# Post-norm transformer layer: rotary grouped-query attention and gated feed-forward

A Trainium2 kernel in raw Bass, and a series of changes to it. Each change is traced through the code, then its result is given.

The kernel projects the input to queries, keys and values, applies rotary embedding, runs softmax attention per key/value group, and follows with an output projection, a normalisation, a gated feed-forward block and a second normalisation. Python `Queue` objects collect the instructions of each engine, and every `do` with a `Count` returns a semaphore point that `wait` can name on another queue. Attention runs in 256 units: `scores` writes one of three `PS2` banks, `Exp` moves it to a slot of `Pb`, and `weigh` accumulates into `PV`, while generators and callbacks spread projections, maxima and loads between the units. Near the end `low_bits` computes `flag` from the low halves of the weight words, and each engine loads it to choose the `exact` or the `full` instruction list. Semaphore waits alone order the engines and the copies.

## The inputs

The reference program's inputs, by name, type and shape:

~~~text
L0_attn_x: float32 [2, 1024, 512]
L0_attn_Wq: float32 [512, 512]
L0_attn_bq: float32 [512]
L0_attn_Wk: float32 [128, 512]
L0_attn_bk: float32 [128]
L0_attn_Wv: float32 [128, 512]
L0_attn_bv: float32 [128]
L0_attn_Wo: float32 [512, 512]
L0_attn_bo: float32 [512]
L0_ffn_gate_w: float32 [1408, 512]
L0_ffn_up_w: float32 [1408, 512]
L0_ffn_down_w: float32 [512, 1408]
L0_ffn_gate_s: float32 [1408]
L0_ffn_up_s: float32 [1408]
L0_ffn_down_s: float32 [512]
~~~

## The kernel

This version passes the check below. Parts that the changes do not touch are left out, as marked.

~~~python
from contextlib import ExitStack
import numpy as np
import concourse.bass as bass
import concourse.mybir as mybir
F32 = mybir.dt.float32
F32R = mybir.dt.float32r
BF16 = mybir.dt.bfloat16
ALU = mybir.AluOpType
ACT = mybir.ActivationFunctionType
AX = mybir.AxisListType
B, T, D = 2, 1024, 512
NKV, HD, F = 8, 16, 1408
KT = D // 128
FI = F // 128
NG = B * NKV
LEAD = 4
NP_ = 8
QPART = (0, 1, 0)
KPART = (0, 0, 1)
NC_ = 16 * len(KPART)
class Count:
    def __init__(self, sem):
        self.sem, self.v = sem, 0
    def add(self, n=1):
        self.v += n
        return (self, self.v)
    def now(self):
        return (self, self.v)
class Queue:
    def __init__(self):
        self.items, self.seen = [], {}
        self.exact, self.full = None, None
    def wait(self, *points):
        for c, v in points:
            if v > self.seen.get(c, 0):
                self.seen[c] = v
                self.items.append(lambda e, c=c, v=v: e.wait_ge(c.sem, v))
    def do(self, fn, c=None, n=1):
        if c is None:
            self.items.append(fn)
            return None
        self.items.append(lambda e: fn(e).then_inc(c.sem, n))
        return c.add(n)
    def run(self, e, flag):
        for f in self.items:
            f(e)
        low_bits = e.value_load(flag)
        with e.If(low_bits < 1):
            for f in self.exact:
                f(e)
        with e.Else():
            for f in self.full:
                f(e)
def post_ln_layer(nc, xT_d, x_d, wqk_d, wv_d, bqk_d, bv_d, wo_d, bo_d, wf_d, gs_d, us_d, ds_d,
                  cos_d, sin_d, id_d, sw_d, sel_d, out_d):
    mscr = nc.dram_tensor("mscr", [2, 2, 4, 512], F32, kind="Internal").ap()
    pscr = nc.dram_tensor("pscr", [2 * 5, 2, 128, 1024], F32, kind="Internal").ap()
    vscr = nc.dram_tensor("vscr", [8, 256, 1024], F32, kind="Internal").ap()
    rscr = nc.dram_tensor("rscr", [8, 8, 1024], F32, kind="Internal").ap()
    with ExitStack() as ctx:
        def sb(name, shape, dt=F32):
            return ctx.enter_context(nc.sbuf_tensor(name, shape, dt))
        counts = []
        def count(name):
            counts.append(Count(ctx.enter_context(nc.semaphore(name))))
            return counts[-1]
        wo = sb("wo", [128, KT, 512])
        x1a = sb("x1a", [128, 8, 512])
        x1b = sb("x1b", [128, 8, 512])
        ds = sb("ds", [128, 512])
        bv = sb("bv", [128, 128])
        bqk = sb("bqk", [128, 5])
        gs = sb("gs", [128, FI])
        us = sb("us", [128, FI])
        ident = sb("ident", [128, 128])
        half = sb("half", [128, 8])
        st = sb("st", [128, 4, 6])
        mv = sb("mv", [128, 4, 2])
        ve = sb("ve", [128, 2, 4])
        nmx = sb("nmx", [128, 2, 16])
        msp = sb("msp", [128, 32], F32R)
        mrow = sb("mrow", [128, 2, 32])
        dn = sb("dn", [128, 64])
        rn = sb("rn", [128, 64])
        lowb = sb("lowb", [128, 1])
        ones = sb("ones", [128, 1])
        flag = sb("flag", [1, 8], mybir.dt.int32)
        base_a = nc.sbuf_base
        A = sb("A", [128, 17152])
        wqk = A[:, 0:2560].rearrange("p (m k c) -> p m k c", m=5, k=KT)
        wv = A[:, 2560:3072].rearrange("p (k c) -> p k c", k=KT)
        xT = A[:, 3072:7168].rearrange("p (h k t) -> p h k t", h=2, k=KT)
        cosT = A[:, 7168:8192]
        sinT = A[:, 8192:9216]
        qraw = [A[:, 9216 + 1024 * i:10240 + 1024 * i] for i in range(2)]
        qrots = [A[:, 11264 + 1024 * i:12288 + 1024 * i] for i in range(2)]
        bo = A[:, 13312:13824]
        swap = A[:, 13824:13952]
        sel_in = A[:, 13952:14720]
        rcos = [A[:, 15488 + 512 * i:16000 + 512 * i] for i in range(3)]
        wf = A[:, 0:16896].rearrange("p (i j c) -> p i j c", i=FI, j=3)
        NB_ = 9216 + 512 * NP_ + 2208 + 1024 + 6144 + 1024
        base = nc.sbuf_base
        Bn = sb("Bn", [128, NB_])
        def at(name, off, shape, dt=F32):
            return nc.alloc_sbuf_tensor_at(name, shape, dt, offset=base + off)
        sel = at("sel", base_a - base + 4 * 14720, [128, 6, 128], F32R)
        hi_r = [at(f"hi_r{i}", base_a - base + 4 * (11264 + 1024 * i), [128, 1024], F32R) for i in range(2)]
        lo_r = [at(f"lo_r{i}", base_a - base + 4 * (9216 + 1024 * i), [128, 1024], F32R) for i in range(2)]
        o = 0
        Qt, Kt = [], []
        for i in range(3):
            Qt.append(at(f"Qt{i}", 4 * o, [128, 2, 1024], F32R))
            Kt.append(at(f"Kt{i}", 4 * o + 8192, [128, 1024], F32R))
            o += 3072
        Pb = [Bn[:, o + 512 * i:o + 512 * i + 512] for i in range(NP_)]
        o += 512 * NP_
        Vflat = Bn[:, o:o + 2208]
        Vp = Bn[:, o:o + 2176].rearrange("p (b t v c) -> p b t v c", b=B, t=8, v=NKV)
        vo = o
        o += 2208
        pvs = [Bn[:, o + 512 * i:o + 512 * i + 512] for i in range(2)]
        o += 1024
        AT = [Bn[:, o + 1024 * i:o + 1024 * i + 1024] for i in range(6)]
        o += 6144
        RB = Bn[:, o:o + 1024]
        o += 1024
        assert o == NB_
        PSA = ctx.enter_context(nc.psum_tensor("PSA", [128, 4, 512], F32))
        PS2 = ctx.enter_context(nc.psum_tensor("PS2", [128, 3, 512], F32))
        PV = ctx.enter_context(nc.psum_tensor("PV", [128, 512], F32))
        sp, pe, act, dve, pool = (Queue() for _ in range(5))
        def load(dst, src, name, q=sp):
            c = count(name)
            return q.do(lambda e: e.dma_start(dst, src), c, 16)
# ... lines 136 to 148 left out
        for m in (1, 2, 3):
            r_wqk[m] = load(wqk[:, m], wqk_d[:, m], f"l_wq{m}")
        r_id = load(ident[:, :], id_d, "l_id2")
        r_late = {}
        def load_late(*names):
            where = {"wo": (wo[:, :, :], wo_d), "bo": (bo, bo_d), "ds": (ds[:, :], ds_d), "gs": (gs[:, :], gs_d),
                     "us": (us[:, :], us_d)}
            for nm in names:
                r_late[nm] = load(*where[nm], f"l_{nm}")
        def load_x(b, part):
            t = slice(2 * part, 2 * part + 2)
            r_late[f"x{b}{part}"] = load(x1[b][:, t, :], x_d[b][:, t, :], f"l_x{b}{part}")
        x1 = [x1a[:, :, :], x1b[:, :, :]]
        c_cst = count("c_cst")
        dve.do(lambda e: e.memset(Vflat, 1.0), c_cst)
        for i in range(3):
            for p in (32, 96):
                dve.do(lambda e, i=i, p=p: e.memset(Kt[i][p:p + 18, :].bitcast(F32), 1.0), c_cst)
        dve.do(lambda e: e.memset(ones[:, :], 1.0), c_cst)
        r_cst = dve.do(lambda e: e.memset(half[:, :], -0.5), c_cst)
        r_v1 = (c_cst, 1)
        c_xb = count("c_xb")
        r_xb = []
        def add_bo(b):
            pool.wait(r_late["bo"])
            for t in range(8):
                pool.wait(r_late[f"x{b}{t // 2}"])
                v = pool.do(lambda e, t=t: e.tensor_tensor(x1[b][:, t, :], x1[b][:, t, :], bo, ALU.add), c_xb)
            r_xb.append(v)
        c_fill = count("c_fill")
        c_rel = [count("c_rel0"), count("c_rel1")]
        ring = [1]
        def slot():
            s = 1 - ring[0]
            ring[0] = s
            pe.wait(c_rel[s].now())
            return s, PSA[:, 2 * s:2 * s + 2, :]
        c_ev = count("c_ev")
        c_rot = [count(f"c_rot{i}") for i in range(2)]
        c_rp = count("c_rp")
        c_hm = count("c_hm")
        c_rpp = count("c_rpp")
        c_rep = [count(f"c_rep{i}") for i in range(3)]
        c_v = count("c_v")
        qn = [0]
        free_raw = [(), ()]
        c_parts = [count(f"c_parts{i}") for i in range(2)]
        r_parts = {}
        last_xT = {}
        def product(ps, b, m, h, k, c):
            pe.wait(r_wqk[m], r_xT[b][h])
            last_xT[b] = pe.do(lambda e: e.matmul(ps, wqk[:, m, k, :], xT[:, h, k, :], start=(k == 0), stop=(k == KT - 1)),
                               c)
            return last_xT[b]
        free2 = [(), (), (), ()]
        s2n = [0]
        def bank2(i):
            return PS2[:, i, :] if i < 3 else PV[:, :]
        def next_banks():
            return s2n[0] % 3, (s2n[0] + 2) % 3
        def project(b, m, banks=None):
            fine = banks is not None
            banks = banks or next_banks()
            i = qn[0] % 2
            qn[0] += 1
            raw, qrot = qraw[i], qrots[i]
            for h in range(2):
                ps = bank2(banks[h])
                pe.wait(*free2[banks[h]])
                for k in range(KT):
                    r = product(ps, b, m, h, k, c_fill if k == KT - 1 else None)
                    if fine and (h, k) != (1, KT - 1):
                        if k == KT - 1:
                            evacuate_raw(m, raw, h, ps, r, i, banks)
                        yield
                r_ev = evacuate_raw(m, raw, h, ps, r, i, banks) if h == 1 or not fine else None
            sp.wait(r_ev)
            sp.do(lambda e: e.dma_start(qrot[0:64, :], raw[64:128, :]), c_rot[i], 16)
            r_rot = sp.do(lambda e: e.dma_start(qrot[64:128, :], raw[0:64, :]), c_rot[i], 16)
            if fine:
                yield
                pool.wait(r_turn[max(r_turn)])
            pool.wait(r_ev, r_rot, r_cos, r_sin)
            pool.do(lambda e: e.tensor_tensor(raw, raw, cosT, ALU.mult), c_rpp)
            r = pool.do(lambda e: e.tensor_tensor(qrot, qrot, sinT, ALU.mult), c_rpp)
            pool.wait(r)
            r = pool.do(lambda e: e.tensor_tensor(raw, raw, qrot, ALU.add), c_rpp)
            yield
            act.wait(r)
            r = act.do(lambda e: e.copy(qrot.bitcast(F32R), raw), c_hm)
            pool.wait(r)
            r = pool.do(lambda e: e.tensor_tensor(raw, raw, qrot, ALU.subtract), c_rpp)
            yield
            sp.wait(r)
            write_parts(b, m, i, qrots[i], qraw[i])
        def evacuate_raw(m, raw, h, ps, r, i, banks):
            act.wait(r, r_bqk, *free_raw[i])
            r = act.do(lambda e: e.activation(raw[:, 512 * h:512 * h + 512], ps, ACT.Identity, bias=bqk[:, m:m + 1]), c_ev)
            free2[banks[h]] = (r,)
            return r
        def write_parts(b, m, i, *parts):
            for a, part in enumerate(parts):
                r_parts[b, m] = sp.do(lambda e, a=a, part=part: e.dma_start(pscr[5 * b + m, a], part), c_parts[i], 16)
            free_raw[i] = (r_parts[b, m],)
        c_swp = count("c_swp")
        c_cs = count("c_cs")
        c_lo = count("c_lo")
        def cols_of(i, h):
            return [x[:, 512 * h:512 * h + 512] for x in (qraw[i], qrots[i], cosT, sinT)]
        def swap_pairs(i, h, bank, r_ev):
            raw = cols_of(i, h)[0]
            pe.wait(r_ev, r_swap)
            return pe.do(lambda e: e.matmul(bank, swap, raw, start=True, stop=True), c_swp)
        def cosines(i, h, dst, r_ev):
            raw, _, cos, _ = cols_of(i, h)
            pool.wait(r_ev, r_cos)
            return pool.do(lambda e: e.tensor_tensor(dst, raw, cos, ALU.mult), c_cs)
        def sines(i, h, bank, rc, r_sw, r_c):
            raw, qrot, _, sin = cols_of(i, h)
            dve.wait(r_sw, r_sin)
            r_free = dve.do(lambda e: e.tensor_tensor(qrot, bank, sin, ALU.mult), c_rp)
            dve.wait(r_free, r_c)
            return r_free, dve.do(lambda e: e.tensor_tensor(raw, rc, qrot, ALU.add), c_rp)
        def split(i, h, r, q, c):
            raw = cols_of(i, h)[0]
            act.wait(r)
            hi, lo = (x[i][:, 512 * h:512 * h + 512] for x in (hi_r, lo_r))
            r = act.do(lambda e: e.copy(hi, raw), c_hm)
            q.wait(r)
            return q.do(lambda e: e.tensor_tensor(lo, raw, hi.bitcast(F32), ALU.subtract), c)
        c_sel = count("c_sel")
        c_pick = [count(f"c_pick{i}") for i in range(2)]
        def pick(i, h, m0, bank, r):
            pe.wait(r, r_selr)
            for j, x in enumerate((hi_r, lo_r)):
                v = pe.do(lambda e, j=j, x=x: e.matmul(bank, sel[:, m0 + j, :], x[i][:, 512 * h:512 * h + 512],
                                                       start=(j == 0), stop=(j == 1)), c_sel if j else None)
            return v
        def place(q, dst, src, r):
            q.wait(r)
            if q is act:
                return q.do(lambda e: e.copy(dst, src), c_pick[0])
            return q.do(lambda e: e.tensor_copy(dst, src), c_pick[1])
        def values(b, banks=None):
            fine = banks is not None
            banks = banks or next_banks()
            pe.wait(r_wv)
            for t in range(8):
                h = t // 4
                pe.wait(r_xT[b][h], *free2[banks[h]])
                for k in range(KT):
                    r = pe.do(lambda e, t=t, k=k, ps=bank2(banks[h]): e.matmul(
# ... lines 301 to 319 left out
        r_rep = {}
        def gather(n):
            b, kv = divmod(n, NKV)
            i = n % 3
            if n >= 3:
                sp.wait(r_s2last[n - 3])
            sp.wait(r_parts[b, 4])
            h0 = 4 * (kv % 2)
            ks = pscr[5 * b + 4].rearrange("a (r h) t -> a r h t", h=8)[:, :, kv, :]
            qs = pscr[5 * b + kv // 2].rearrange("a (r h) t -> a r h t", h=8)
            for p in (0, 64):
                for j in range(3):
                    sp.do(lambda e, p=p, j=j: e.dma_start(
                        Kt[i][p + 16 * j:p + 16 * j + 16, :].bitcast(F32), ks[KPART[j]]), c_rep[i], 16)
            sp.wait(r_parts[b, kv // 2])
            for p in (0, 64):
                h = h0 + p // 32
                for j in range(3):
                    v = sp.do(lambda e, p=p, h=h, j=j: e.dma_start(
                        Qt[i][p + 16 * j:p + 16 * j + 16, :, :].bitcast(F32), qs[QPART[j], :, h:h + 2, :]),
                        c_rep[i], 16)
            r_rep[n, 0] = r_rep[n, 1] = (v,)
# ... lines 342 to 345 left out
        def maxima(n, g, qt):
# ... lines 347 to 349 left out
            for h in range(2):
                p = 64 * (g // 2)
                r = pe.do(lambda e, h=h, p=p: e.matmul(
                    ps[:, h, :], Qt[i][p:p + NC_, g % 2, 128 * qt:128 * qt + 128],
                    Kt[i][p:p + NC_, 512 * h:512 * h + 512], start=True, stop=True),
                          c_fill if h == 1 else None)
                if h == 0:
                    yield
            dve.wait(r)
            hh = 2 * n + qt // 4
            if hh >= 2:
                dve.wait(r_msp[hh - 2])
            c0 = 4 * g + qt % 4
            r_mxs[hh, s] = dve.do(lambda e: e.tensor_reduce(nmx[:, hh % 2, c0:c0 + 1], ps, AX.XY, ALU.max,
                                                            negate=True), c_rel[s])
        r_mxs = {}
        r_msp = {}
        def turn_max(hh):
            n, qh = divmod(hh, 2)
            i, top = n % 3, nmx[:, hh % 2, :]
            dve.wait(r_mxs[hh, 0], r_mxs[hh, 1])
            if hh >= 1:
                dve.wait(r_turn[hh - 1])
            r = dve.do(lambda e: e.tensor_copy(msp[:, 0:16], top), c_ms)
            dve.wait(r)
# ... lines 375 to 377 left out
            if hh >= 2:
                dve.wait(r_mw[hh - 2])
            r_turn[hh] = dve.do(lambda e: e.transpose(mrow[:, hh % 2, :], msp[:, :].bitcast(F32)), c_ms)
            sp.wait(r_turn[hh])
            if hh >= 2:
                sp.wait(r_mr[hh - 2])
# ... lines 384 to 386 left out
            for p in (0, 64):
                r_mr[hh] = sp.do(lambda e, p=p: e.dma_start(
                    Qt[i][p + NC_:p + NC_ + 2, :, 512 * qh:512 * qh + 512].bitcast(F32),
                    mscr[hh % 2, :, p // 32:p // 32 + 2]), c_mr[i], 16)
        r_turn = {}
        r_mw = {}
        c_s2 = count("c_s2")
        c_exp = count("c_exp")
        c_pv = count("c_pv")
        c_pve = count("c_pve")
        r_exp = {}
        r_pv = {}
        r_pve = {}
        c_num = [count(f"c_num{i}") for i in range(2)]
        c_dr = count("c_dr")
        c_rc = count("c_rc")
        c_rw = count("c_rw")
        c_rb = count("c_rb")
        c_at = count("c_at")
        r_at = {}
        r_num = {}
        r_pj = {}
        r_den = {}
        def scores(n, qh, kt, g):
            i = n % 3
            c = s2n[0]
            s2n[0] += 1
            pe.wait(*free2[c % 3])
            pe.wait(r_mr[2 * n + qh], *r_rep[n, qh])
            rows = slice(64 * (g // 2), 64 * (g // 2) + NC_ + 2)
            r = pe.do(lambda e: e.matmul(PS2[:, c % 3, :], Kt[i][rows, 128 * kt:128 * kt + 128],
                                         Qt[i][rows, g % 2, 512 * qh:512 * qh + 512], start=True, stop=True), c_s2)
            r_s2last[n] = r
            act.wait(r)
            if c >= NP_:
                act.wait(r_pv[(c - NP_) // 4])
            r_exp[c] = act.do(lambda e: e.activation(Pb[c % NP_], PS2[:, c % 3, :], ACT.Exp, scale=0.25), c_exp)
            free2[c % 3] = (r_exp[c],)
        def weigh(u):
            n, w = divmod(u, 16)
            qh, kt = divmod(w, 8)
            b, kv = divmod(n, NKV)
            if kt == 0:
                pe.wait(r_vp[b], *(free2[3] if u == 0 else ()))
                if u >= 8:
                    pe.wait(r_pve[2 * n + qh - 1])
            for g in range(4):
                c = 4 * u + g
                pe.wait(r_exp[c])
                r = pe.do(lambda e, g=g, c=c: e.matmul(
                    PV[32 * g:32 * g + 32, :],
                    Bn[:, vo + ((b * 8 + kt) * NKV + kv) * 17:vo + ((b * 8 + kt) * NKV + kv) * 17 + 32],
                    Pb[c % NP_], start=(kt == 0), stop=(kt == 7), tile_position=(0, 32 * g)),
                    c_pv if g == 3 else None)
            r_pv[u] = r
            if kt == 7:
                finish(n, qh, r)
        def finish(n, qh, r):
            b, kv = divmod(n, NKV)
            h = 2 * n + qh
            kc = b * 4 + kv // 2
            act.wait(r)
# ... lines 449 to 451 left out
            sp.wait(r_pve[h])
            rows = slice(128 * (kv % 2), 128 * (kv % 2) + 128)
            v = sp.do(lambda e: e.dma_start(vscr[kc, rows, 512 * qh:512 * qh + 512], pvs[h % 2]), c_num[h % 2], 16)
            r_num[h] = (v,)
            if kv % 2 == 1 and qh == 1:
                if kc < 7:
                    regroup(kc)
        def regroup(kc):
            sp.wait(*r_num[4 * kc + 2], *r_num[4 * kc + 3])
            if kc >= 1:
                sp.wait(r_recip[kc - 1])
            src = vscr[kc].rearrange("(h r) t -> h r t", r=32)
            r = sp.do(lambda e: e.dma_start(dn[:, :], src[:, 16, :].rearrange("h (a c) -> h a c", c=64)), c_dr, 16)
            dve_later.append((kc, r))
            if kc >= 6:
                sp.wait(r_pj[0])
            r_nr[kc] = sp.do(lambda e: e.dma_start(AT[kc % 6], src[:, 0:16, :]), c_nr[kc % 2], 16)
# ... lines 469 to 473 left out
        def reciprocals():
            while dve_later:
# ... lines 476 to 486 left out
                r = sp.do(lambda e: e.dma_start(
                    RB, rscr[kc].rearrange("(h o) t -> h o t", o=1).to_broadcast([8, 16, 1024])), c_rb, 16)
                at = AT[kc % 6]
                pool.wait(r, r_nr[kc])
                r_at[kc] = pool.do(lambda e: e.tensor_tensor(at, at, RB, ALU.mult), c_at)
        c_y = count("c_y")
        c_st = count("c_st")
        c_ve = count("c_ve")
        c_x1 = count("c_x1")
        r_x1 = {}
        def normalise(dst, src, r_src, done, then):
            n = len(src)
            dve.wait(*r_src, *last_ln)
# ... lines 500 to 516 left out
        def out_project(b, t2):
            pe.wait(r_late["wo"])
            if b == 0:
                banks = next_banks()
# ... lines 521 to 525 left out
            for j in range(2):
                t = 2 * t2 + j
                if b == 0:
                    pe.wait(*free2[banks[j]])
                for k in range(KT):
                    kc = 4 * b + k
# ... lines 532 to 544 left out
        def whole(*gens):
            for g in gens:
                for _ in g:
                    pass
        def spread(gen, n, w, gaps):
            blocks.setdefault((n, w), []).append(gen)
            u = 16 * n + w
            for gap in gaps:
                u += gap
                background.setdefault(divmod(u, 16), []).append(lambda: next(gen, None))
        blocks, before = {}, {}
        cur = [0]
        background = {}
        def put(n, w, f):
            background.setdefault((n, w), []).append(f)
        pe.wait(r_v1)
# ... lines 561 to 565 left out
        def fill(i, h, *ks):
            m = (4, 0)[i]
            for k in ks:
                r = product(banks[i][:, h, :], 0, m, h, k, c_fill if k == KT - 1 else None)
            return r
        def evacuate(i, h, r):
            act.wait(r, r_bqk)
            raw = cols_of(i, h)[0]
            return act.do(lambda e: e.activation(raw, banks[i][:, h, :], ACT.Identity,
                                                 bias=bqk[:, (4, 0)[i]:(4, 0)[i] + 1]), c_ev)
        def place_k(h, r):
            v = []
            for p, q in ((0, act), (64, dve)):
                v.append(place(q, Kt[0][p:p + NC_, 512 * h:512 * h + 512], banks[0][p:p + NC_, h, :], r))
            return v
# ... lines 581 to 609 left out
        for a, q in ((0, act), (1, dve)):
            p_q = pick(1, 0, 2 + 2 * a, PS2[:, a, :], d_q0)
            v_q0.append(place(q, Qt[0][:, a, 0:512], PS2[:, a, :], p_q))
        r_rep[0, 0] = (*v_k, *v_q0)
        free2[0:3] = [(v_q0[0],), (v_q0[1],), (f_q0,)]
        pe.wait(*v_k, e_q1)
        qn[0] = 2
        def second_half():
# ... lines 618 to 625 left out
            r = pool.do(lambda e: e.tensor_tensor(raw, raw, qrot, ALU.add), c_cs)
            yield
            d = split(1, 1, r, pool, c_cs)
            yield
            v = []
            for a, bank in ((0, PS2[:, 2, :]), (1, PV[:, :])):
                p = pick(1, 1, 2 + 2 * a, bank, d)
                v.append(place(act, Qt[0][:, a, 512:1024], bank, p))
            r_rep[0, 1] = v
            free2[2:4] = [(v[0],), (v[1],)]
            sp.wait(d_k1)
            write_parts(0, 4, 0, *(x[0][:, :].bitcast(F32) for x in (hi_r, lo_r)))
# ... lines 638 to 640 left out
            free_raw[1] += (p,)
            yield
        stream = [(n, qt, g) for n in range(NG) for qh in range(2) for qt in range(4 * qh, 4 * qh + 4)
                  for g in (2, 0, 3, 1)]
        def steps():
            for k, (n, qt, g) in enumerate(stream):
                yield from maxima(n, g, qt)
                if k % 16 == 15:
                    turn_max(k // 16)
                yield
        halves = steps()
        def advance(k):
            for _ in range(k):
                next(halves, None)
        half1 = second_half()
        vals = values(0, (0, 1))
        advance(4)
        next(half1)
        next(vals)
        for k in range(7):
            advance(4)
            if k == 2:
                next(half1)
            if k == 4:
                next(half1)
                second = project(0, 1, (2, 3))
            if k < 4:
                next(vals)
                next(vals, None)
            else:
                next(second)
                next(second)
        third = project(0, 2, (0, 3))
        fine = [second, second, *[third] * 8]
        for k in range(LEAD):
            advance(4)
            for _ in range(3 if k < 2 else 2):
                next(fine.pop(0))
            if k == 0:
                next(second)
                gather(1)
        for w, g in ((2, second), (3, second), (4, third), (8, third), (9, third)):
            put(0, w, lambda g=g: next(g, None))
        put(0, 0, lambda: load_late("wo", "bo", "ds", "gs", "us"))
        for part in range(4):
            put(part // 2, 8 * (part % 2), lambda part=part: load_x(0, part))
            put(2 + part // 2, 8 * (part % 2), lambda part=part: load_x(1, part))
        put(2, 5, lambda: add_bo(0))
        put(3, 13, lambda: add_bo(1))
        spread(project(0, 3), 1, 11, (6, 2))
        def load_b1():
            sp.wait(last_xT[0])
            for h in range(2):
                r_xT[1][h] = load(xT[:, h], xT_d[1, h], f"l_xTb{h}")
        put(3, 0, load_b1)
        spread(project(1, 4), 4, 3, (6, 2))
        spread(project(1, 0), 5, 3, (6, 2))
# ... lines 698 to 701 left out
        def load_ffn(i):
            sp.wait(last_xT[1])
            if i >= 4:
                sp.wait(r_parts[1, 2], r_parts[1, 3], r_xb[1])
            r_w[i] = load(wf[:, i], wf_d[:, i], f"l_wf{i}")
        c_low = count("c_low")
        c_flag = count("c_flag")
        U16 = mybir.dt.uint16
        lowsum, lowf = at("lowsum", 80512, [128, 512])[:, :], at("lowf", 78464, [128, 512])[:, :]
        r_low = []
        def add_low(i):
            low = wf[:, i].rearrange("p j c -> p (j c)").bitcast(U16).rearrange("p (j c two) -> p j c two", j=3, two=2)
            pool.wait(r_w[i])
            if i == 0:
                pool.wait(r_pj[0])
            for j in range(3):
                pool.wait(*r_low[-1:])
                dst = lowsum if (i, j) == (0, 0) else lowf
                r_low.append(pool.do(lambda e, j=j, dst=dst: e.tensor_copy(dst, low[:, j, :, 0]), c_low))
                if dst is lowf:
                    pool.wait(r_low[-1])
                    r_low.append(pool.do(lambda e: e.tensor_tensor(lowsum, lowsum, lowf, ALU.add), c_low))
        def low_bits():
            dve.wait(r_low[-1])
            r = dve.do(lambda e: e.tensor_reduce(lowb[:, :], lowsum, AX.X, ALU.max), c_flag)
            r_low.append(r)
            yield
            s, ps = slot()
            pe.wait(r, r_cst)
            r = pe.do(lambda e: e.matmul(ps[0:1, 0, 0:1], lowb[:, :], ones[:, :], start=True, stop=True), c_fill)
            dve.wait(r)
            r = dve.do(lambda e: e.tensor_scalar(flag[0:1, 0:1], ps[0:1, 0, 0:1], 0.0, None, ALU.is_gt), c_rel[s])
            yield
            for q in (sp, pe, act, dve, pool):
                q.wait(r)
            yield
        outs = [out_project(0, t2) for t2 in range(4)]
        for t2 in range(4):
            spread(outs[t2], 9 + t2 // 2, 3 + 8 * (t2 % 2), ())
        for t2, (n, w) in enumerate(((9, 11), (10, 3), (10, 11), (11, 3))):
            before[n, w] = lambda t2=t2: whole(outs[t2])
        for n in range(NG):
            if n + 2 < NG:
                put(n, {0: 10, 6: 5}.get(n, 3), lambda n=n: gather(n + 2))
        for i in range(FI):
            w = 11 * 16 + 14 + i if i < 4 else 12 * 16 + 13 + 2 * (i - 4)
            put(w // 16, w % 16, lambda i=i: load_ffn(i))
            w = 12 * 16 + 5 + 8 * (i // 2)
            put(w // 16, w % 16, lambda i=i: add_low(i))
        look = low_bits()
        for n, w in ((15, 0), (15, 1), (15, 2)):
            put(n, w, lambda: next(look))
        U = 16 * NG
        SPLIT = U - 13
        def unit(u, fill=None):
            if u < U:
                n, w = divmod(u, 16)
                qh, kt = divmod(w, 8)
                for g in range(4):
                    scores(n, qh, kt, g)
                    advance(1)
                for _ in range(4):
                    if fill:
                        next(fill)
                cur[0] = u
                if (n, w) in before:
                    before[n, w]()
            if u >= 1:
                if u == U and fill:
                    for _ in range(4):
                        next(fill)
                weigh(u - 1)
            if u < U:
                for gen in blocks.get((n, w), []):
                    next(gen)
                if w == 3:
                    reciprocals()
                for f in background.get((n, w), []):
                    f()
# ... lines 781 to 793 left out
        c_wr = [[count(f"c_wr{i}_{p}") for p in range(2)] for i in range(FI)]
        def bank(t):
            return PS2[:, t, :] if t < 3 else PV[:, :]
        sg = [at("sg0", 8192, [128, 512])[:, :], at("sg1", 28672, [128, 512])[:, :]]
        hTx = [[at(f"hT{p}{i}", 2048 * (2 * i + j), [128, 512], F32R) for j, p in enumerate("hl")] for i in range(2)]
        x1Tx = [[at(f"x1T{p}{n}", o + 8192 * j, [128, KT, 512], F32R) for j, p in enumerate("hl")]
                for n, o in enumerate((12288, 32 * ((base_a + 8223) // 32) - base))]
        wplace = ([32768, 34816, 10240] + [53248, 55296, 30720] + [74368, 76416, 78464] + [80512, 94848]
                  + [36864 + 2048 * j for j in range(8)] + [57344 + 2048 * j for j in range(4)]
                  + [66176 + 2048 * j for j in range(4)] + [82560 + 2048 * j for j in range(6)])
        wr = [[at(f"wr{i}_{j}", wplace[3 * i + j], [128, 512], F32R) for j in range(3)] for i in range(FI)]
        x1Tf = [at("x1Tf0", 10240, [128, KT, 512]), at("x1Tf1", 36864, [128, KT, 512])]
        hTf = [at(f"hTf{i}", 30720 + 2048 * i, [128, 512])[:, :] for i in range(3)]
        def copy_weights(i, part, *waits):
            sp.wait(r_w[i], *waits)
            for j in ((0, 1), (2,))[part]:
                r_wr[i, part] = sp.do(lambda e, j=j: e.dma_start(wr[i][j][:, :].bitcast(F32), wf[:, i, j]),
                                      c_wr[i][part], 16)
        r_wr = {}
        free_b = []
        def feed_forward(exact):
# ... lines 815 to 822 left out
            def turn_x1(tb, pair):
# ... lines 824 to 834 left out
                if tb > 0 or not exact:
                    act.wait(r, r_s2last[NG - 2])
                if exact:
                    dve.wait(r_s2last[NG - 2])
                if exact and tb >= 1:
                    waits = [r_wr[i, p] for i in range(1, 5) for p in range(2)] if tb == 1 else [r_gu[tb - 2]]
# ... lines 841 to 863 left out
            def gate_up(tb, i):
# ... lines 865 to 873 left out
                for j in range(2):
                    if early:
                        pe.wait(r_exp[4 * U - 3 + j])
                    for k in range(KT):
                        if exact:
# ... lines 879 to 890 left out
                q = tb * FI + i
                act.wait(r, r_late["gs"], r_s2last[NG - 1])
                if q >= 2:
                    act.wait(r_h[q - 2])
                r = act.do(lambda e: e.activation(sg[q % 2], ps[:, 0, :], ACT.Silu, scale=gs[:, i:i + 1]), c_sg)
                dve.wait(r, r_late["us"])
                dve.wait(*(() if exact else free_b))
                if exact:
# ... lines 899 to 908 left out
                if exact:
# ... lines 910 to 916 left out
                    r_h[q] = r
            def down_tile(tb, i, t, done):
                q = tb * FI + i
                pe.wait(r_h[q])
# ... lines 921 to 931 left out
            def down(tb, i):
                q = tb * FI + i
                if i == 0:
                    pe.wait(*([r_exp[4 * U - 1], r_pve[2 * NG - 1]] if tb == 0 else r_zf[tb - 1]))
                    if exact and tb == 0:
                        pe.wait(r_bank[2])
                for t in range(4):
                    r = down_tile(tb, i, t, c_dn if t == 3 else None)
                r_dn[q] = r
            def second_norm(tb):
                b = tb // 2
                r_zf[tb] = []
                dve.wait(r_dn[tb * FI + FI - 1], r_late["ds"])
                if exact:
                    dve.wait(*(r_wr[i, p] for i in range(2) for p in range(2)))
# ... lines 947 to 956 left out
                yield from normalise(zz, zz, [r], c_o, got.append)
                sp.wait(got[0])
                for t in range(4):
                    t0 = 512 * tb + 128 * t
                    v = sp.do(lambda e, t=t, t0=t0: e.dma_start(out_d[t0:t0 + 128, :], zz[t]), c_out[t // 2], 16)
                    r_zd[t // 2] = (v,)
            def last_norm():
# ... lines 964 to 966 left out
                r_dn[3 * FI + FI - 1] = got[3]
                dve.wait(r_late["ds"], *last_ln)
                r_add, r_pow = {}, {}
                def scale(t):
                    dve.wait(got[t], *r_zd[t // 2])
                    r = dve.do(lambda e: e.tensor_tensor(zz[t], bank(t), ds[:, :], ALU.mult), c_z)
                    q, c = (dve, c_z) if t == 3 else (pool, c_za)
                    q.wait(r)
                    r_add[t] = q.do(lambda e: e.tensor_tensor(zz[t], zz[t], x1[1][:, 4 + t, :], ALU.add), c)
                def measure(t):
                    dve.wait(r_add[t])
                    r = dve.do(lambda e: e.bn_stats(st[:, t, :], zz[t]), c_st)
                    dve.wait(r)
                    r = dve.do(lambda e: e.bn_aggr(mv[:, t, :], st[:, t, :]), c_st)
                    pool.wait(r)
                    r = pool.do(lambda e: e.tensor_scalar(ve[:, 0, t:t + 1], mv[:, t, 1:2], 1e-5, None, ALU.add), c_ve)
                    pool.wait(r)
                    r_pow[t] = pool.do(lambda e: e.tensor_tensor(ve[:, 1, t:t + 1], ve[:, 0, t:t + 1],
                                                                 half[:, 0:1], ALU.pow), c_ve)
                def store(t):
                    dve.wait(r_pow[t])
                    r = dve.do(lambda e: e.tensor_scalar(zz[t], zz[t], mv[:, t, 0:1], ve[:, 1, t:t + 1],
                                                         ALU.subtract, ALU.mult), c_o)
                    sp.wait(r)
                    t0 = 512 * 3 + 128 * t
                    sp.do(lambda e: e.dma_start(out_d[t0:t0 + 128, :], zz[t]), c_out[t // 2], 16)
# ... lines 993 to 1019 left out
            OP = 5 if exact else 3
# ... lines 1021 to 1064 left out
        queues = (sp, pe, act, dve, pool)
        for i, waits in enumerate(((r_s2last[NG - 2],), (r_s2last[NG - 2], r_pv[8 * 16 - 1]), (r_pj[0],), ())):
            copy_weights(i, 0, *waits, *((r_low[-1],) if i == 3 else ()))
            if 1 <= i < 3:
# ... lines 1069 to 1087 left out
        def _(e):
            sp.run(e, flag[0:1, 0:1])
        @block.tensor
        def _(e):
            pe.run(e, flag[0:1, 0:1])
        @block.scalar
        def _(e):
            act.run(e, flag[0:1, 0:1])
        @block.vector
        def _(e):
            dve.run(e, flag[0:1, 0:1])
        @block.gpsimd
        def _(e):
            pool.run(e, flag[0:1, 0:1])
def select_rows():
    sel = np.zeros((128, 6, 128), np.float32)
    for s in range(2):
        for j in range(3):
            for r in range(16):
                row = 64 * s + 16 * j + r
                sel[8 * r, KPART[j], row] = 1
                for a in range(2):
                    sel[8 * r + 2 * s + a, 2 + 2 * a + QPART[j], row] = 1
    return sel
def kernel(**inputs):
# ... lines 1113 to 1148 left out
    args = [nc.dram_tensor(k, v.shape, mybir.dt.from_np(v.dtype), kind="ExternalInput").ap()
            for k, v in arrays.items()]
    out = nc.dram_tensor("out_dram", (B * T, D), F32, kind="ExternalOutput").ap()
# ... lines 1152 to 1155 left out
~~~

## The check

Each version is built for the chip and then run in the instruction-level simulator with its race detector on. The run must end, and the outputs must be finite and agree with the reference within bounds. A version can fail by a data race (a PSUM bank conflict among them), a semaphore race, a deadlock, NaN or inf, wrong values, a read of memory that it has not written, or a refusal by the build. The simulator fills memory that was never written with NaN and refuses most reads of bytes that still belong to an earlier tile.

## Change 1, to the kernel above

~~~diff
--- before.py
+++ after.py
@@ -746,11 +746,11 @@
         for i in range(FI):
             w = 11 * 16 + 14 + i if i < 4 else 12 * 16 + 13 + 2 * (i - 4)
             put(w // 16, w % 16, lambda i=i: load_ffn(i))
-            w = 12 * 16 + 5 + 8 * (i // 2)
+            w = 12 * 16 + 4 + 3 * i
             put(w // 16, w % 16, lambda i=i: add_low(i))
         look = low_bits()
-        for n, w in ((15, 0), (15, 1), (15, 2)):
-            put(n, w, lambda: next(look))
+        put(14, 12, lambda: next(look))
+        put(15, 2, lambda: next(look))
         U = 16 * NG
         SPLIT = U - 13
         def unit(u, fill=None):
~~~

The change spaces the `add_low` calls three units apart and advances `low_bits` with one `next(look)` at (14, 12) and one at (15, 2). Two things are to be checked: whether `r_low[-1]` covers the last `add_low` when `low_bits` emits its `tensor_reduce`, and whether every engine queue waits for the write of `flag` before `value_load(flag)`.

`FI` is 1408 / 128 = 11, so the last `add_low` runs at 192 + 4 + 30 = 226, which is (14, 2), after `load_ffn(10)` at 217. `low_bits` first advances at (14, 12), unit 236. The additions chain through `pool.wait(*r_low[-1:])` and put 5 + 10 * 6 = 65 increments on `c_low`, so `dve.wait(r_low[-1])` asks for 65. The reduction covers every `add_low`.

`low_bits` has three `yield` lines. The first `next(look)` stops after the `tensor_reduce`. The second runs the matmul and the `tensor_scalar` into `flag`, and stops at the second `yield`. The loop `for q in (sp, pe, act, dve, pool):` with `q.wait(r)` stands behind that `yield`, and there is no third `next(look)`, so none of the five queues receives its wait.

`run` issues a queue's items and then the load `low_bits = e.value_load(flag)`. The write of `flag` is a DVE instruction that sits behind a DVE reduction and a PE matmul, and the loading engines are not held for it. A load can therefore meet bytes of `flag` that nothing has written yet.

Verdict: it reads memory that it has not written, or goes out of bounds.

Result: the version read memory that it had not written, or went out of bounds.

~~~text
RuntimeError: Attempt to read data for sbuf tensor flag (id: 26) accessed memory that's uninitialized
~~~

## Change 2, to the kernel above

~~~diff
--- before.py
+++ after.py
@@ -225,9 +225,6 @@
             sp.wait(r_ev)
             sp.do(lambda e: e.dma_start(qrot[0:64, :], raw[64:128, :]), c_rot[i], 16)
             r_rot = sp.do(lambda e: e.dma_start(qrot[64:128, :], raw[0:64, :]), c_rot[i], 16)
-            if fine:
-                yield
-                pool.wait(r_turn[max(r_turn)])
             pool.wait(r_ev, r_rot, r_cos, r_sin)
             pool.do(lambda e: e.tensor_tensor(raw, raw, cosT, ALU.mult), c_rpp)
             r = pool.do(lambda e: e.tensor_tensor(qrot, qrot, sinT, ALU.mult), c_rpp)
~~~

The change removes from `project`, for calls with explicit `banks`, one `yield` and the `pool` wait on the newest `r_turn`. Two things are to be checked: whether every bare `next` on `second` and `third` still meets a `yield`, and whether the remaining waits order the `pool` multiplies after all earlier accesses to `raw` and `qrot`.

With `banks` given, `project` yields after seven of its eight products, all but (1, 3). Two later `yield` lines remain, so there are 9. `second` takes six bare `next` calls for `k` = 4, 5, 6, two through `fine` and one at `k == 0`, which is 9; `third` takes 8 through `fine`. All further calls are `next(g, None)`, which absorbs the end. `second` reaches `write_parts` at (0, 2), before `gather(2)` at (0, 10) reads `r_parts[0, 1]`, and `third` reaches it at (0, 8). Every bare `next` meets a `yield`.

Two activations write `raw`; both count on `c_ev`, and `r_ev` is the later value, so it includes both. They wait on `*free_raw[i]`, which holds the point of the earlier `write_parts` copies. The two swap copies follow `sp.wait(r_ev)`, read `raw`, write `qrot`, and each add 16 to `c_rot[i]`; `r_rot` includes both.

`pool.wait(r_ev, r_rot, r_cos, r_sin)` therefore stands behind every writer and reader of the pair. The dropped point, `r_turn`, marks a transpose from `msp` into `mrow`, which neither multiplication touches.

Verdict: it passes the check.

Result: the version passed the check.

## Change 3, to the kernel above

~~~diff
--- before.py
+++ after.py
@@ -411,17 +411,26 @@
             i = n % 3
             c = s2n[0]
             s2n[0] += 1
-            pe.wait(*free2[c % 3])
             pe.wait(r_mr[2 * n + qh], *r_rep[n, qh])
             rows = slice(64 * (g // 2), 64 * (g // 2) + NC_ + 2)
-            r = pe.do(lambda e: e.matmul(PS2[:, c % 3, :], Kt[i][rows, 128 * kt:128 * kt + 128],
-                                         Qt[i][rows, g % 2, 512 * qh:512 * qh + 512], start=True, stop=True), c_s2)
-            r_s2last[n] = r
-            act.wait(r)
+            pieces = ((0, 256), (256, 512)) if g in (0, 3) else ((0, 512),)
+            bank, p = PS2[:, c % 3, :], Pb[c % NP_]
+            got = []
+            for j, (a, z) in enumerate(pieces):
+                free = free2[c % 3]
+                pe.wait(*(free[j:j + 1] if g == 3 else free))
+                got.append(pe.do(lambda e, a=a, z=z: e.matmul(
+                    bank[:, a:z], Kt[i][rows, 128 * kt:128 * kt + 128],
+                    Qt[i][rows, g % 2, 512 * qh + a:512 * qh + z], start=True, stop=True), c_s2))
+            r_s2last[n] = got[-1]
             if c >= NP_:
                 act.wait(r_pv[(c - NP_) // 4])
-            r_exp[c] = act.do(lambda e: e.activation(Pb[c % NP_], PS2[:, c % 3, :], ACT.Exp, scale=0.25), c_exp)
-            free2[c % 3] = (r_exp[c],)
+            done = []
+            for r, (a, z) in zip(got, pieces) if g == 0 else ((got[-1], (0, 512)),):
+                act.wait(r)
+                done.append(act.do(lambda e, a=a, z=z: e.activation(p[:, a:z], bank[:, a:z], ACT.Exp, scale=0.25), c_exp))
+            r_exp[c] = done[-1]
+            free2[c % 3] = tuple(done)
         def weigh(u):
             n, w = divmod(u, 16)
             qh, kt = divmod(w, 8)
~~~

The change splits the `scores` matmul into two column halves for `g` 0 and 3, and the `Exp` into halves for `g` 0. Two things are to be checked: whether `free2[c % 3]` holds the two `Exp` points of `g == 0`, in order, when `g == 3` slices it, and whether `pe` and `act` never access one `PS2` bank in conflict.

`s2n[0]` grows by one per `scores` call, so `g == 3` uses c + 3, the same bank modulo 3 as `g == 0`. The calls for `g` 1 and 2 set the other two entries, and `next(fill)` runs only after the four calls. `free2[c % 3]` thus still holds the two `Exp` points of `g == 0`, in column order, when `free[j:j + 1]` slices it.

One slice `PS2[:, c % 3, :]` is 512 fp32 values, 2048 bytes, exactly one bank. In unit 0, `g == 0`, PE queues the matmul into `bank[:, 0:256]`, raising `c_s2` to 1, and then the one into `bank[:, 256:512]`, raising it to 2. The first `Exp` waits only on `got[0]`, that is 1, and reads columns 0 to 255 while PE may be writing 256 to 511 on the same 128 partitions.

The Trainium skill ("PSUM — Partial Sum Buffer") makes two engines in one bank and quadrant an error even at disjoint columns. A second fault has the same form: the first half of `g == 3` waits only for the first `Exp` while the second reads that bank. It is queued three calls later, so the `g == 0` pair is met first.

Verdict: it fails with a data race.

Result: the version failed with a data race.

~~~text
PsumBankConflict: PSUM bank conflict (core 0): Activation READ(PS2) and the earlier PE WRITE(PS2) both use PSUM bank 4, partitions 0-31, and nothing orders them: the earlier instruction is PE instruction #133 and engine Activation is only synchronized with PE instructions through #132. Two engines may not access one 2048-byte PSUM bank within the same 32-partition quadrant at the same time, reads included and whether or not their bytes overlap (here partitions 0-127 on PE and 0-127 on Activation): the bank is one single-ported RAM per partition and the hardware does not arbitrate. On trn2 the NEFF runs to completion and NRT reports TRAINIUM_NC_ERROR_TYPE_PSUM_COLLISION (NRT_EXEC_COMPLETED_WITH_ERR, code 1004), a colliding read can return corrupted data and a colliding Activation or DVE write is mostly dropped; measured for every pairing of a PE write, an Activation read or write and a DVE read or write in one block, clean across quadrants and across banks. Order the two with a semaphore wait, or put them on different banks. (neuron-cc's scheduler fences such pairs, in a pass concourse does not run; Tile serializes the accesses to each PSUM bank.)
[cut]
~~~
